# A change to a kernel

A Trainium2 kernel in raw Bass. Each change is traced through the code before it is run; then its result is given, and at the end why.

## The inputs

The reference program's inputs, by name, type and shape:

~~~text
x: float32 [1, 512, 512]
ctx_1024: float32 [1, 8192, 512]
L0_xattn_Wq: float32 [512, 512]
L0_xattn_bq: float32 [512]
L0_xattn_Wk: float32 [512, 512]
L0_xattn_bk: float32 [512]
L0_xattn_Wv: float32 [512, 512]
L0_xattn_bv: float32 [512]
L0_xattn_Wo: float32 [512, 512]
L0_xattn_bo: float32 [512]
L0_attn_mask: int32 [4, 1024]
L0_attn_Wq: float32 [512, 512]
L0_attn_bq: float32 [512]
L0_attn_Wk: float32 [512, 512]
L0_attn_bk: float32 [512]
L0_attn_Wv: float32 [512, 512]
L0_attn_bv: float32 [512]
L0_attn_Wo: float32 [512, 512]
L0_attn_bo: float32 [512]
L0_ffn_router_w: float32 [8, 512]
L0_ffn_router_b: float32 [8]
L0_ffn_expert_weights: float32 [8, 512, 512]
~~~

## The kernel

This version passes the check below. Parts that the changes do not touch are left out, as marked.

~~~python
import math
from contextlib import ExitStack
import numpy as np
import concourse.bass as bass
from concourse import mybir
F32 = mybir.dt.float32
F32R = mybir.dt.float32r
U32 = mybir.dt.uint32
ACT = mybir.ActivationFunctionType
ALU = mybir.AluOpType
AX = mybir.AxisListType
P = 128
S = 512
D = 512
C = D // P
KEYS = 8192
H = 16
HD = D // H
KB = 512
BLOCKS = KEYS // KB
KT = KEYS // P
EPS = 1e-5
QUADS = KT // 4
SLOTS = 16
AHEAD = 8
PV_LAG = 2
UNITS = C * (KEYS // 512)
PARTS = UNITS + 1
BANKS = 3
LOADS = 4
OWNER = "BABAPBABAPBAPBAP"
POOL_QUADS = [q for q in range(QUADS) if OWNER[q] in "AB"]
VEC_QUADS = [q for q in range(QUADS) if OWNER[q] == "A"]
PE_QUADS = [q for q in range(QUADS) if OWNER[q] == "P"]
class Chain:
    def __init__(self, eng, sem):
        self.eng, self.sem, self.n = eng, sem, 0
    def __call__(self, instruction):
        self.n += 1
        instruction.then_inc(self.sem, 1)
        self.eng.wait_ge(self.sem, self.n)
def norm_on_vector(dve, link, x4, xn, stats, mv, rstd, var_ready, std_ready, xn_ready, n):
    for t in range(C):
        link(dve.bn_stats(stats[:, t, :], x4[:, t, :]))
    for t in range(C):
        link(dve.bn_aggr(mv[:, t, :], stats[:, t, :]))
    dve.tensor_scalar(rstd[:, 0:C], mv[:, :, 1], EPS, None, ALU.add).then_inc(var_ready, 1)
    dve.wait_ge(std_ready, n)
    link(dve.reciprocal(rstd[:, 2 * C:3 * C], rstd[:, C:2 * C]))
    for t in range(C):
        dve.tensor_scalar(xn[:, t, :], x4[:, t, :], mv[:, t, 0:1],
                          rstd[:, 2 * C + t:2 * C + t + 1], ALU.subtract, ALU.mult).then_inc(xn_ready, 1)
def project_context(nc, ins, scratch, ident, ones, stacks, maxima, room):
# ... lines 54 to 56 left out
    with ExitStack() as ctx:
        def sb(name, shape, dt=F32):
            return ctx.enter_context(nc.sbuf_tensor(name, shape, dt))
        def sem(name):
            return ctx.enter_context(nc.semaphore(name))
        whi = sb("whi", [P, 2, C, D], F32R)
        wlo = sb("wlo", [P, 2, C, D], F32R)
# ... lines 64 to 71 left out
        stats = sb("stats", [P, C, 6])
        mv = sb("mv", [P, C, 2])
        rstd = sb("rstd", [P, 3 * C])
        bank = [ctx.enter_context(nc.psum_tensor(f"proj{j}", [P, 512], F32)) for j in range(8)]
        first_in = [sem(f"first_in{c}") for c in range(C)]
        first_hi, first_lo = sem("first_hi"), sem("first_lo")
        x_in, wv_in, wq_in, bias_in, ident_done = sem("x_in"), sem("wv_in"), sem("wq_in"), sem("bias_in"), sem("ident_done")
        ctx_in = sem("ctx_in")
        wv_hi, wv_lo, chi_done, clo_done = sem("wv_hi"), sem("wv_lo"), sem("chi_done"), sem("clo_done")
        var_ready, std_ready, xn_ready, xnT_psum, xnT_ready = sem("var_ready"), sem("std_ready"), sem("xn_ready"), sem("xnT_psum"), sem("xnT_ready")
# ... lines 82 to 87 left out
        vec = sem("vec_chain")
# ... lines 89 to 158 left out
        def _(pool):
# ... lines 160 to 162 left out
            pool.affine_select(out=ident[:, :], in_=ident[:, :], compare_op=ALU.not_equal, fill=1.0,
                               base=0, pattern=[[-1, P]], channel_multiplier=1).then_inc(ident_done, 1)
# ... lines 165 to 222 left out
        def _(dve):
            link = Chain(dve, vec)
# ... lines 225 to 289 left out
        def _(pe):
# ... lines 291 to 306 left out
            def values(b, u, first, tiles=range(C)):
                for t in tiles:
                    if t >= 2:
                        pe.wait_ge(va_done, 2 * b + t - 1)
                    elif not first:
                        pe.wait_ge(vv_done, 2 * (b - 1) + t + 1)
                    for c in range(C):
                        for x, w, n in ((chi, whi, 0), (chi, wlo, 1), (clo, whi, 2)):
                            m = pe.matmul(bank[4 + t % 2][:, :], x[:, u, c, t * P:(t + 1) * P], w[:, 1, c, :],
                                          start=c == 0 and n == 0, stop=c == C - 1 and n == 2)
                    m.then_inc(proj_done, 1)
# ... lines 318 to 373 left out
    return sum(2 for k in VEC_QUADS if k <= q) - 1
def attend(nc, scratch, ident, ones, stacks, maxima, o_part, den_d):
# ... lines 376 to 378 left out
    with ExitStack() as ctx:
        def sb(name, shape, dt=F32):
            return ctx.enter_context(nc.sbuf_tensor(name, shape, dt))
        def ps(name, shape):
            return ctx.enter_context(nc.psum_tensor(name, shape, F32))
        def sem(name):
            return ctx.enter_context(nc.semaphore(name))
# ... lines 386 to 402 left out
        def _(sp):
            def rows(h):
# ... lines 405 to 446 left out
        def _(pe):
# ... lines 448 to 474 left out
            def values(i, u, h, q, first):
# ... lines 476 to 489 left out
                if q == QUADS - 1:
                    pe.wait_ge(pool_added, pool_adds(QUADS) * (h + 1))
                    pe.wait_ge(vec_added, vec_adds(QUADS) * (h + 1))
# ... lines 493 to 495 left out
            def pair(i, first, last):
                for u in range(2):
                    h = 2 * i + u
                    exps, parts_done = KT * h, [PARTS * (h + d) for d in (1, 2)]
                    for q in range(QUADS):
                        for j, (d, n) in enumerate(units_beside(q)):
                            scores(i, u, h, exps, 4 * q + j, first)
                            if not last or u + d < 2:
                                unit(i + (u + d) // 2, (u + d) % 2, h + d, parts_done[d - 1], n)
                            if n == 1 and not (last and u == 1):
                                turn((u + d - 1) % 2, h + d - 1)
                            if j != 1:
                                continue
                            if q >= PV_LAG:
                                values(i, u, h, q - PV_LAG, first and u == 0)
                            elif u == 1:
                                values(i, 0, h - 1, q + QUADS - PV_LAG, first)
                            elif not first:
                                values(i - 1, 1, h - 1, q + QUADS - PV_LAG, False)
            pair(0, True, False)
            with pe.Fori(1, H // 2 - 1) as i:
                pair(i, False, False)
            pair(H // 2 - 1, False, True)
            pe.wait_ge(exp_done, KT * H)
            for q in range(QUADS - PV_LAG, QUADS):
                values(H // 2 - 1, 1, H - 1, q, False)
        @block.vector
        def _(dve):
            def unit(u, h, base, n):
                dve.wait_ge(p1_ready, base + n + 1)
# ... lines 526 to 532 left out
            def add(u, h, q, j, first):
                total, done = vec_adds(QUADS), vec_adds(q) - 2 + j - 2
                tiles = [prob[:, (4 * q + k) % SLOTS, :] for k in range(4)]
                if q == VEC_QUADS[0]:
                    if j == 2:
                        dve.wait_ge(exp_done, KT * h + 4 * q + 4)
                        if not first:
                            dve.wait_ge(den_done, h - 1)
                        dve.tensor_tensor(vec_sum[:, u, :], tiles[2], tiles[3], ALU.add).then_inc(vec_added, 1)
                    return
                dve.wait_ge(exp_done, KT * h + 4 * q + j + 1)
                dve.wait_ge(vec_added, total * h + done)
                dve.tensor_tensor(vec_sum[:, u, :], tiles[j], vec_sum[:, u, :], ALU.add).then_inc(vec_added, 1)
# ... lines 546 to 560 left out
        def _(pool):
            def add(u, h, q, first):
                total, done = pool_adds(QUADS), pool_adds(q) - 1 - (OWNER[q] == "B")
                two = prob[:, (4 * q) % SLOTS:(4 * q) % SLOTS + 4, :].rearrange("p (a b) n -> p a (b n)", a=2)
                if q == POOL_QUADS[0]:
                    pool.wait_ge(exp_done, KT * h + 4 * q + 4)
                    if not first:
                        pool.wait_ge(den_done, h - 1)
                    pool.tensor_tensor(pool_sum[:, u, :], two[:, 0], two[:, 1], ALU.add).then_inc(pool_added, 1)
                else:
                    for a in range(1 + (OWNER[q] == "B")):
                        pool.wait_ge(exp_done, KT * h + 4 * q + 2 * a + 2)
                        pool.wait_ge(pool_added, total * h + done + a)
                        pool.tensor_tensor(pool_sum[:, u, :], two[:, a], pool_sum[:, u, :], ALU.add).then_inc(pool_added, 1)
# ... lines 575 to 577 left out
            with pool.Fori(1, H // 2) as i:
                for u in range(2):
                    for q in POOL_QUADS:
                        add(u, 2 * i + u, q, False)
        @block.scalar
        def _(act):
            def exponentials(u, h, q, js, first):
                for j in js:
                    k = 4 * q + j
                    if j == 0:
                        back, at = (0, q - 4) if q >= 4 else (1, q - 4 + QUADS)
                        if not (first and u == 0 and back):
                            act.wait_ge(pv_done, QUADS * (h - back) + at + 1)
                            if at in POOL_QUADS:
                                act.wait_ge(pool_added, pool_adds(QUADS) * (h - back) + pool_adds(at))
                            if at in VEC_QUADS:
                                act.wait_ge(vec_added, vec_adds(QUADS) * (h - back) + vec_adds(at))
                    act.wait_ge(score_ready, KT * h + k + 1)
                    act.activation(prob[:, k % SLOTS, :], score[bank_of(u, k)][:, :], ACT.Exp, scale=1.0 / math.sqrt(HD)).then_inc(exp_done, 1)
            def copy_turn(u, h):
                act.wait_ge(turned, h + 1)
                act.activation(q2[KS:KM, u, :], pass1[bank_of(1 - u, 2)][0:1, 0:S], ACT.Copy, scale=-1.0).then_inc(turn_copied, 1)
            def evacuate(u, h, first):
                act.wait_ge(pv_done, QUADS * (h + 1))
                act.activation(o_part[:, bass.ds(h, 1), :].rearrange("p h n -> p (h n)"), out_ps[:, :], ACT.Copy).then_inc(o_evac, 1)
# ... lines 603 to 605 left out
                act.activation(den_sb[:, u, :], den_ps[:, :], ACT.Copy).then_inc(den_evac, 1)
            def pair(i, first, last):
                for u in range(2):
                    h = 2 * i + u
                    for q in range(QUADS):
# ... lines 611 to 614 left out
                        exponentials(u, h, q, (2, 3), first)
                        if q == PV_LAG - 1 and not (first and u == 0):
                            evacuate((u + 1) % 2, h - 1, first)
            pair(0, True, False)
            with act.Fori(1, H // 2 - 1) as i:
                pair(i, False, False)
            pair(H // 2 - 1, False, True)
# ... lines 622 to 657 stand in the diff
        rstd = sb("rstd3", [P, 3 * C])
        pr = sb("pr", [P, C, E])
        top = sb("top", [P, C, 8])
        topi = sb("topi", [P, C, 8], U32)
        topf = sb("topf", [P, C, 8])
        small = sb("small", [P, 8, C])
        coef = sb("coef", [P, C, E])
# ... lines 665 to 821 stand in the diff
                    act.wait_ge(att_mul, g - 1)
# ... lines 823 to 889 stand in the diff
            dve.wait_ge(exps, C)
            link(dve.reciprocal(small[:, 2, :], small[:, 1, :]))
            for t in range(C):
                link(dve.tensor_scalar(pr[:, t, :], pr[:, t, :], small[:, 2, t:t + 1], None, ALU.mult))
            for t in range(C):
                link(dve.max(top[:, t, :], pr[:, t, :]))
# ... lines 896 to 924 left out
def perceiver(nc, ins, out):
# ... lines 926 to 929 left out
    v_d = nc.dram_tensor("values", (H, P, BLOCKS, C * HD), F32, kind="Internal").ap()
    den_d = nc.dram_tensor("denominators", (4, H, S), F32, kind="Internal").ap()
    scratch = (khi_d, klo_d, qhi_d, qlo_d, v_d)
    with ExitStack() as ctx:
        ident = ctx.enter_context(nc.sbuf_tensor("ident", [P, P], F32))
        ones = ctx.enter_context(nc.sbuf_tensor("ones", [P, P], F32))
        o_part = ctx.enter_context(nc.sbuf_tensor("o_part", [P, H, S], F32))
# ... lines 937 to 946 left out
def kernel(**inputs):
# ... lines 948 to 950 left out
    def column(b):
        return b.reshape(C, P).T
    arrays = {
        "x": a["x"][0], "ctxT": a["ctx_1024"][0].T,
        "xWq": a["L0_xattn_Wq"], "xWk": a["L0_xattn_Wk"], "xWv": a["L0_xattn_Wv"], "xWo": a["L0_xattn_Wo"],
        "xbq_col": column(a["L0_xattn_bq"]), "xbk_col": column(a["L0_xattn_bk"]),
# ... lines 957 to 963 stand in the diff
    arrays = {f"in_{k}": np.ascontiguousarray(v) for k, v in arrays.items()}
    ins = {k[3:]: nc.dram_tensor(k, v.shape, mybir.dt.from_np(v.dtype), kind="ExternalInput").ap() for k, v in arrays.items()}
    out = nc.dram_tensor("out", (S, D), F32, kind="ExternalOutput").ap()
    perceiver(nc, ins, out)
    r = run_bass_kernel_spmd(nc, [arrays], core_ids=[0])
    return r.results[0]["out"].reshape(1, S, D)
~~~

## The check

Each version is built for the chip and then run in the instruction-level simulator with its race detector on. The run must end, and the outputs must be finite and agree with the reference within bounds. A version can fail by a data race, a semaphore race, a deadlock, NaN or inf, wrong values, a read of memory that it has not written, or a refusal by the build. The simulator fills memory that was never written with NaN and refuses most reads of bytes that still belong to an earlier tile.

## Change 1, to the kernel above

~~~diff
--- before.py
+++ after.py
@@ -622,36 +622,48 @@
             evacuate(1, H - 1, False)
 def finish(nc, ins, out, ident, ones, o_part, den_d):
     E = ins["experts"].shape[0]
+    LINEAR_Q, LINEAR_K, LINEAR_V, LINEAR_O, EXPERTS = 1, 2, 3, 4, 5
+    WEIGHTS = EXPERTS + E
+    RING = 3
     with ExitStack() as ctx:
         def sb(name, shape, dt=F32):
             return ctx.enter_context(nc.sbuf_tensor(name, shape, dt))
         def sem(name):
             return ctx.enter_context(nc.semaphore(name))
-        W = sb("w_small", [P, 4, C, D])
-        RING = 4
-        ex = sb("experts_sb", [P, RING, C, D])
+        raw = sb("w_raw", [P, RING, C, D])
+        whi = sb("w_high", [P, 2, C, D], F32R)
+        wlo = sb("w_low", [P, 2, C, D], F32R)
         x4 = sb("res", [P, C, D])
         xn = sb("xn3", [P, C, D])
-        xnT = sb("xnT3", [P, C, S])
-        attT = sb("attT", [P, C, S])
-        qT = sb("qT", [P, C, S])
-        kT = sb("kT", [P, C, S])
-        v = sb("v_lin", [P, C, D])
-        widths = [S - t * P for t in range(C)]
-        starts = [sum(widths[:t]) for t in range(C)]
-        A = sb("masked", [P, 4, sum(widths)])
+        xhi = sb("xnT_high", [P, C, S], F32R)
+        xlo = sb("xnT_low", [P, C, S], F32R)
+        att = sb("att", [P, C, S])
+        ahi = sb("att_high", [P, C, S], F32R)
+        alo = sb("att_low", [P, C, S], F32R)
+        qT, kT, v, kk = (o_part[:, j * C:(j + 1) * C, :] for j in range(4))
+        masked = sb("masked", [P, 2, 4, S])
+        state = sb("state", [P, 2, C, P])
         tmp = sb("tmp", [P, 2, S])
-        tmp2 = sb("tmp2", [P, 2, S])
+        up = sb("up", [P, 2, S])
+        down = sb("down", [P, 2, S])
+        rec = sb("rec", [P, 2, S])
         den64 = sb("den64", [4 * H, S])
         rden = sb("rden", [H, S])
         sel16 = sb("sel16", [4 * H, H])
         sel32 = sb("sel32", [P, HD])
         spread = sb("spread", [H, C, P])
-        mask = sb("mask", [P, S])
+        mask = sb("mask", [P, 4, P])
+        diag = sb("diag", [P, 4, P])
         cols = sb("bias_cols", [P, 3, C])
         rows = sb("bias_rows", [1, 3, D])
+        BR = HD + 1
+        brow = sb("bias_split", [BR, 3, D], F32R)
+        brow_ones = sb("bias_ones", [BR, P], F32R)
         rw = sb("router", [P, C, E])
-        rbias = sb("router_bias", [1, E])
+        rwhi = sb("router_high", [P, C, E], F32R)
+        rwlo = sb("router_low", [P, C, E], F32R)
+        rbias = sb("router_bias", [E, 1])
+        lgT = sb("logitsT", [E, S])
         iota = sb("iota", [P, E])
         stats = sb("stats3", [P, C, 6])
         mv = sb("mv3", [P, C, 2])
@@ -665,157 +677,252 @@
         coef2 = sb("coef2", [P, C, E])
         bank = [ctx.enter_context(nc.psum_tensor(f"fin{j}", [P, 512], F32)) for j in range(8)]
         consts, den_in, x_in, biases_in = sem("consts"), sem("den_in"), sem("x3_in"), sem("biases_in")
-        w_in = [sem(f"w3_in{j}") for j in range(5)]
-        ex_in = [sem(f"ex_in{j}") for j in range(RING)]
-        pe_done, act_done, vec = sem("pe_done"), sem("act_done"), sem("vec_chain3")
-        den16_ps, rden_ready, spread_ps, spread_sb, o_sum, att_mul, att_ready = (sem(n) for n in (
-            "den16_ps", "rden_ready", "spread_ps", "spread_sb", "o_sum", "att_mul", "att_ready"))
-        wo_ps, res_ready = sem("wo_ps"), sem("res_ready")
-        var_ready, std_ready, xn_ready, xnT_ps, xnT_ready = (sem(n) for n in ("var3", "std3", "xn3_ready", "xnT3_ps", "xnT3_ready"))
-        qk_ps, neg_ready, elu_parts, qk_ready, v_ps, v_ready = (sem(n) for n in ("qk_ps", "neg_ready", "elu_parts", "qk_ready", "v_ps", "v3_ready"))
-        a_ps, a_ready, lin_ps, den_plus, lin_ready = (sem(n) for n in ("a_ps", "a_ready", "lin_ps", "den_plus", "lin_ready"))
-        logit_ps, negmax, exps, coef_ready, y_ps, y_added, stored = (sem(n) for n in (
-            "logit_ps", "negmax", "exps", "coef_ready", "y_ps", "y_added", "stored"))
-        CONSTS = 1 + 4 + 1 + 4 + 1 + 1 + 1 + 1 + 1
+        raw_in = [sem(f"raw_in{j}") for j in range(RING)]
+        w_hi, w_lo = sem("w_hi"), sem("w_lo")
+        rows_hi, rows_lo, router_hi, router_lo = sem("rows_hi"), sem("rows_lo"), sem("router_hi"), sem("router_lo")
+        vec, pool_vec, act_done = sem("vec_chain3"), sem("pool_chain3"), sem("act_done")
+        den16_ps, rden_ready, spread_ps, spread_sb, o_sum, att_mul, ahi_ready, alo_ready = (sem(n) for n in (
+            "den16_ps", "rden_ready", "spread_ps", "spread_sb", "o_sum", "att_mul", "ahi_ready", "alo_ready"))
+        alo_first = sem("alo_first")
+        wo_ps, added = sem("wo_ps"), sem("added")
+        var_ready, std_ready, xn_ready, xT_ps, xhi_ready, xlo_ready = (sem(n) for n in ("var3", "std3", "xn3_ready", "xT_ps", "xhi_ready", "xlo_ready"))
+        qk_ps, neg_ready, elu_parts, qk_ready, v_ps, v_ready, kk_ps, kk_ready = (sem(n) for n in (
+            "qk_ps", "neg_ready", "elu_parts", "qk_ready", "v_ps", "v3_ready", "kk_ps", "kk_ready"))
+        a_ps, a_ready, lin_ps, lin_out, rec_ready, state_ps, state_ready = (sem(n) for n in (
+            "a_ps", "a_ready", "lin_ps", "lin_out", "rec_ready", "state_ps", "state_ready"))
+        rt_ps, lgT_ready, logit_ps, negmax, exps, y_ps, y_added, stored = (sem(n) for n in (
+            "rt_ps", "lgT_ready", "logit_ps", "negmax", "exps", "y_ps", "y_added", "stored"))
+        CONSTS = 1 + 4 + 1 + 4 + 1 + 1 + 3 + 2 + 1 + 2
         block = ctx.enter_context(nc.Block())
         def chunks(a):
             return a.rearrange("(c p) n -> p c n", p=P)
+        def tokens(t):
+            return slice(t * P, (t + 1) * P)
         @block.sync
         def _(sp):
+            weights = [ins[n] for n in ("xWo", "aWq", "aWk", "aWv", "aWo")] + [ins["experts"][e] for e in range(E)]
+            def load(w):
+                if w >= RING:
+                    sp.wait_ge(w_lo, w - RING + 1)
+                sp.dma_start(raw[:, w % RING], chunks(weights[w])).then_inc(raw_in[w % RING], 16)
             sp.dma_start(den64[:, :], den_d.rearrange("j h n -> (j h) n")).then_inc(den_in, 16)
-            sp.dma_start(W[:, 0], chunks(ins["xWo"])).then_inc(w_in[0], 16)
-            sp.dma_start(x4[:, :, :], chunks(ins["x"])).then_inc(x_in, 16)
+            load(0)
             sp.dma_start(cols[:, :, :], ins["bias_cols"]).then_inc(biases_in, 16)
             sp.dma_start(rows[:, :, :], ins["bias_rows"]).then_inc(biases_in, 16)
             sp.dma_start(rbias[:, :], ins["router_b"]).then_inc(biases_in, 16)
             sp.dma_start(rw[:, :, :], chunks(ins["router_wT"])).then_inc(biases_in, 16)
-            for j, name in enumerate(("aWq", "aWk", "aWv")):
-                sp.dma_start(W[:, 1 + j], chunks(ins[name])).then_inc(w_in[1 + j], 16)
-            for e in range(RING):
-                sp.dma_start(ex[:, e], chunks(ins["experts"][e])).then_inc(ex_in[e], 16)
-            sp.wait_ge(wo_ps, C)
-            sp.dma_start(W[:, 0], chunks(ins["aWo"])).then_inc(w_in[4], 16)
-            for e in range(RING, E):
-                sp.wait_ge(y_ps, C * (e - RING + 1))
-                sp.dma_start(ex[:, e % RING], chunks(ins["experts"][e])).then_inc(ex_in[e % RING], 16)
+            sp.dma_start(x4[:, :, :], chunks(ins["x"])).then_inc(x_in, 16)
+            for w in range(1, WEIGHTS):
+                load(w)
             for t in range(C):
                 sp.wait_ge(y_added, C * (E - 1) + t + 1)
-                sp.dma_start(out[t * P:(t + 1) * P, :], x4[:, t, :]).then_inc(stored, 16)
+                sp.dma_start(out[tokens(t), :], x4[:, t, :]).then_inc(stored, 16)
             sp.wait_ge(stored, 16 * C)
         @block.gpsimd
         def _(pool):
             link = Chain(pool, consts)
+            link(pool.memset(sel32[:, :], 0.0))
+            for j in range(4):
+                link(pool.affine_select(out=sel32[:, :], in_=sel32[:, :], compare_op=ALU.not_equal, fill=1.0,
+                                        base=-HD * j, pattern=[[-1, HD]], channel_multiplier=1))
             link(pool.memset(sel16[:, :], 0.0))
             for j in range(4):
                 link(pool.affine_select(out=sel16[:, :], in_=sel16[:, :], compare_op=ALU.not_equal, fill=1.0,
                                         base=-H * j, pattern=[[-1, H]], channel_multiplier=1))
-            link(pool.memset(sel32[:, :], 0.0))
-            for j in range(4):
-                link(pool.affine_select(out=sel32[:, :], in_=sel32[:, :], compare_op=ALU.not_equal, fill=1.0,
-                                        base=-HD * j, pattern=[[-1, HD]], channel_multiplier=1))
             link(pool.memset(spread[:, :, :], 0.0))
             sp_v = spread[:, :, :].rearrange("h c (l d) -> h c l d", d=HD)
             link(pool.affine_select(out=sp_v, in_=sp_v, compare_op=ALU.not_equal, fill=1.0,
                                     base=0, pattern=[[-4, C], [-1, 4], [0, HD]], channel_multiplier=1))
-            link(pool.memset(mask[:, :], 1.0))
-            link(pool.affine_select(out=mask[:, :], in_=mask[:, :], compare_op=ALU.is_ge, fill=0.0,
-                                    base=0, pattern=[[1, S]], channel_multiplier=-1))
+            link(pool.memset(brow[:, :, :].bitcast(F32), 0.0))
+            link(pool.memset(brow_ones[:, :].bitcast(F32), 1.0))
+            link(pool.memset(diag[:, :, :], 1.0))
+            d_v = diag[:, :, :].rearrange("p a (j d) -> p a j d", d=HD)
+            link(pool.affine_select(out=d_v, in_=d_v, compare_op=ALU.is_ge, fill=0.0,
+                                    base=0, pattern=[[0, 4], [-HD, 4], [0, HD]], channel_multiplier=1))
+            link(pool.affine_select(out=d_v, in_=d_v, compare_op=ALU.is_ge, fill=0.0,
+                                    base=HD - 1, pattern=[[0, 4], [HD, 4], [0, HD]], channel_multiplier=-1))
+            link(pool.memset(mask[:, :, :], 1.0))
+            link(pool.affine_select(out=mask[:, :, :], in_=mask[:, :, :], compare_op=ALU.is_ge, fill=0.0,
+                                    base=0, pattern=[[0, 4], [1, P]], channel_multiplier=-1))
             link(pool.iota(iota[:, :], pattern=[[1, E]], base=0, channel_multiplier=0,
                            allow_small_or_imprecise_dtypes=True))
-        def norm_transpose(pe, n):
+            def split_low(w):
+                pool.wait_ge(w_hi, w + 1)
+                pool.tensor_tensor(wlo[:, w % 2], raw[:, w % RING], whi[:, w % 2].bitcast(F32), ALU.subtract).then_inc(w_lo, 1)
+            for w in range(EXPERTS + 1):
+                split_low(w)
+            vlink = Chain(pool, pool_vec)
             for c in range(C):
-                pe.wait_ge(xn_ready, C * n)
-                for t in range(C):
-                    m = pe.transpose(bank[c][:, t * P:(t + 1) * P], xn[:, t, c * P:(c + 1) * P], ident[:, :])
-                m.then_inc(xnT_ps, 1)
-            pe.wait_ge(xnT_ready, C * n)
-        def out_projection(pe, n):
-            for t in range(C):
-                for c in range(C):
-                    pe.matmul(bank[4 + t][:, :], attT[:, c, t * P:(t + 1) * P], W[:, 0, c, :], start=c == 0, stop=False)
-                pe.matmul(bank[4 + t][:, :], ones[0:1, :], rows[0:1, 2 * n, :], start=False, stop=True).then_inc(wo_ps, 1)
+                pool.wait_ge(rec_ready, c + 1)
+                a = att[:, :, tokens(c)]
+                vlink(pool.tensor_tensor(a, up[:, c % 2, :].rearrange("p (g n) -> p g n", g=C),
+                                         rec[:, c % 2, :].rearrange("p (g n) -> p g n", g=C), ALU.mult))
+                pool.wait_ge(ahi_ready, C + c + 1)
+                pool.tensor_tensor(alo[:, :, tokens(c)], a, ahi[:, :, tokens(c)].bitcast(F32), ALU.subtract).then_inc(alo_ready, 1)
+            for w in range(EXPERTS + 1, WEIGHTS):
+                split_low(w)
         @block.tensor
         def _(pe):
-            pe.wait_ge(consts, CONSTS)
-            pe.wait_ge(den_in, 16)
-            pe.matmul(bank[0][0:H, :], sel16[:, :], den64[:, :], start=True, stop=True).then_inc(den16_ps, 1)
+            TERMS = ((0, 0), (0, 1), (1, 0))
+            def out_projection(t, b, w, row):
+                for c in range(C):
+                    for n, (i, j) in enumerate(TERMS):
+                        pe.matmul(bank[b][:, :], (ahi, alo)[i][:, c, tokens(t)], (whi, wlo)[j][:, w % 2, c, :],
+                                  start=c == 0 and n == 0, stop=False)
+                pe.matmul(bank[b][:, :], brow_ones[:, :], brow[:, row, :], start=False, stop=True).then_inc(wo_ps, 1)
+            def transpose(t, b, n):
+                pe.wait_ge(xn_ready, C * n + t + 1)
+                for c in range(C):
+                    m = pe.transpose(bank[b][:, tokens(c)], xn[:, t, tokens(c)], ident[:, :])
+                m.then_inc(xT_ps, 1)
+            pe.wait_ge(consts, 5)
             for g in range(C):
                 for l in range(4):
                     m = pe.matmul(bank[4 + g][l * HD:(l + 1) * HD, :], sel32[:, :], o_part[:, 4 * g + l, :], start=True, stop=True)
                 m.then_inc(o_sum, 1)
+            pe.wait_ge(consts, CONSTS)
+            pe.wait_ge(den_in, 16)
+            pe.matmul(bank[0][0:H, :], sel16[:, :], den64[:, :], start=True, stop=True).then_inc(den16_ps, 1)
             pe.wait_ge(rden_ready, 1)
             for g in range(C):
                 pe.matmul(bank[g][:, :], spread[:, g, :], rden[:, :], start=True, stop=True).then_inc(spread_ps, 1)
-            pe.wait_ge(att_ready, C)
-            pe.wait_ge(w_in[0], 16)
-            pe.wait_ge(biases_in, 64)
-            out_projection(pe, 0)
-            norm_transpose(pe, 1)
+            pe.wait_ge(rows_lo, 1)
+            pe.wait_ge(alo_first, C)
+            pe.wait_ge(w_lo, 1)
+            out_projection(0, 4, 0, 0)
+            out_projection(1, 5, 0, 0)
+            transpose(0, 0, 0)
+            out_projection(2, 6, 0, 0)
+            transpose(1, 1, 0)
+            out_projection(3, 7, 0, 0)
+            transpose(2, 2, 0)
+            transpose(3, 3, 0)
+            pe.wait_ge(xlo_ready, C)
             for k in range(2):
-                pe.wait_ge(w_in[1 + k], 16)
+                w = LINEAR_Q + k
+                pe.wait_ge(w_lo, w + 1)
                 for g in range(C):
-                    b = 4 * (1 - k) + g
                     for c in range(C):
-                        m = pe.matmul(bank[b][:, :], W[:, 1 + k, c, g * P:(g + 1) * P], xnT[:, c, :], start=c == 0, stop=c == C - 1)
+                        for n, (i, j) in enumerate(TERMS):
+                            m = pe.matmul(bank[4 * k + g][:, :], (whi, wlo)[j][:, w % 2, c, tokens(g)], (xhi, xlo)[i][:, c, :],
+                                          start=c == 0 and n == 0, stop=c == C - 1 and n == 2)
                     m.then_inc(qk_ps, 1)
-            pe.wait_ge(w_in[3], 16)
+            pe.wait_ge(w_lo, LINEAR_V + 1)
             for t in range(C):
                 pe.wait_ge(elu_parts, t + 1)
                 for c in range(C):
-                    pe.matmul(bank[4 + t][:, :], xnT[:, c, t * P:(t + 1) * P], W[:, 3, c, :], start=c == 0, stop=False)
-                pe.matmul(bank[4 + t][:, :], ones[0:1, :], rows[0:1, 1, :], start=False, stop=True).then_inc(v_ps, 1)
+                    for n, (i, j) in enumerate(TERMS):
+                        pe.matmul(bank[t][:, :], (xhi, xlo)[i][:, c, tokens(t)], (whi, wlo)[j][:, LINEAR_V % 2, c, :],
+                                  start=c == 0 and n == 0, stop=False)
+                pe.matmul(bank[t][:, :], brow_ones[:, :], brow[:, 1, :], start=False, stop=True).then_inc(v_ps, 1)
             pe.wait_ge(qk_ready, 2 * C)
-            n = 0
-            for g in range(C):
+            for t in range(C):
+                for g in range(C):
+                    m = pe.transpose(bank[4 + t][:, tokens(g)], kT[:, g, tokens(t)], ident[:, :])
+                m.then_inc(kk_ps, 1)
+            def causal_scores(c):
                 for l in range(4):
                     r = slice(l * HD, (l + 1) * HD)
-                    for t in range(C):
-                        if n >= 4:
-                            pe.wait_ge(a_ready, n - 3)
-                        pe.matmul(bank[n % 4][:, 0:widths[t]], kT[r, g, t * P:(t + 1) * P], qT[r, g, t * P:],
-                                  start=True, stop=True).then_inc(a_ps, 1)
-                        n += 1
-                pe.wait_ge(v_ready, C)
-                pe.wait_ge(a_ready, 16 * (g + 1))
-                if g >= 2:
-                    pe.wait_ge(lin_ready, g - 1)
-                up, down = bank[4 + 2 * (g % 2)], bank[5 + 2 * (g % 2)]
-                for t in range(C):
-                    for ps, w in ((up, v), (down, None)):
+                    if c == 0:
+                        pe.wait_ge(v_ready, l + 1)
+                    else:
+                        pe.wait_ge(a_ready, 4 * (c - 1) + l + 1)
+                    for g in range(C):
+                        m = pe.matmul(bank[l][:, tokens(g)], kT[r, g, tokens(c)], qT[r, g, tokens(c)], start=True, stop=True)
+                    m.then_inc(a_ps, 1)
+            def sums(c):
+                if c == 0:
+                    pe.wait_ge(kk_ready, C)
+                else:
+                    pe.wait_ge(lin_out, c)
+                    pe.wait_ge(state_ready, 2 * c)
+                pe.wait_ge(a_ready, 4 * (c + 1))
+                for g in range(C):
+                    for b, w in ((4, v), (5, None)):
                         for l in range(4):
-                            lhs = ones[:, 0:HD] if w is None else w[:, t, (4 * g + l) * HD:(4 * g + l + 1) * HD]
-                            m = pe.matmul(ps[l * HD:(l + 1) * HD, t * P:], lhs, A[:, l, starts[t]:starts[t] + widths[t]],
-                                          start=t == 0, stop=t == C - 1)
+                            lhs = ones[:, 0:HD] if w is None else w[:, c, (4 * g + l) * HD:(4 * g + l + 1) * HD]
+                            m = pe.matmul(bank[b][l * HD:(l + 1) * HD, tokens(g)], lhs, masked[:, c % 2, l, tokens(g)],
+                                          start=True, stop=c == 0)
+                    if c:
+                        for j in range(2):
+                            m = pe.matmul(bank[4 + j][:, tokens(g)], state[:, j, g, :], qT[:, g, tokens(c)], start=False, stop=True)
                 m.then_inc(lin_ps, 1)
-            pe.wait_ge(lin_ready, C)
-            pe.wait_ge(w_in[4], 16)
-            out_projection(pe, 1)
-            norm_transpose(pe, 2)
-            for t in range(C):
-                for c in range(C):
-                    pe.matmul(bank[7][:, t * E:(t + 1) * E], xnT[:, c, t * P:(t + 1) * P], rw[:, c, :],
-                              start=t == 0 and c == 0, stop=False, skip_group_check=True)
-                m = pe.matmul(bank[7][:, t * E:(t + 1) * E], ones[0:1, :], rbias[0:1, :], start=False, stop=t == C - 1, skip_group_check=True)
-            m.then_inc(logit_ps, 1)
+                if c < C - 1:
+                    for j in range(2):
+                        for g in range(C):
+                            m = pe.matmul(bank[6 + j][:, tokens(g)], kk[:, c, tokens(g)], (v[:, c, tokens(g)], ones[:, :])[j],
+                                          start=c == 0 and g == 0, stop=True, skip_group_check=True)
+                        m.then_inc(state_ps, 1)
+            def linear_projection(t, b):
+                pe.wait_ge(alo_ready, t + 1)
+                pe.wait_ge(w_lo, LINEAR_O + 1)
+                out_projection(t, b, LINEAR_O, 2)
+            causal_scores(0)
+            sums(0)
+            causal_scores(1)
+            sums(1)
+            pe.wait_ge(a_ready, 4 * 2)
+            linear_projection(0, 3)
+            pe.wait_ge(added, C + 1)
+            causal_scores(2)
+            sums(2)
+            linear_projection(1, 3)
+            pe.wait_ge(added, C + 2)
+            causal_scores(3)
+            sums(3)
+            pe.wait_ge(a_ready, 4 * C)
+            transpose(0, 0, 1)
+            linear_projection(2, 3)
+            transpose(1, 1, 1)
+            pe.wait_ge(state_ready, 2 * (C - 1))
+            linear_projection(3, 6)
+            transpose(2, 2, 1)
+            transpose(3, 7, 1)
+            pe.wait_ge(router_lo, 1)
+            pe.wait_ge(xlo_ready, 2 * C)
+            for c in range(C):
+                for n, (i, j) in enumerate(TERMS):
+                    m = pe.matmul(bank[7][0:E, :], (rwhi, rwlo)[j][:, c, :], (xhi, xlo)[i][:, c, :],
+                                  start=c == 0 and n == 0, stop=c == C - 1 and n == 2)
+            m.then_inc(rt_ps, 1)
             n = 0
             for e in range(E):
-                pe.wait_ge(ex_in[e % RING], 16 * (e // RING + 1))
+                w = EXPERTS + e
+                pe.wait_ge(w_lo, w + 1)
                 for t in range(C):
                     if n >= 7:
                         pe.wait_ge(y_added, n - 6)
+                    elif n == 3:
+                        pe.wait_ge(added, 2 * C)
                     for c in range(C):
-                        m = pe.matmul(bank[n % 7][:, :], xnT[:, c, t * P:(t + 1) * P], ex[:, e % RING, c, :], start=c == 0, stop=c == C - 1)
+                        for k, (i, j) in enumerate(TERMS):
+                            m = pe.matmul(bank[n % 7][:, :], (xhi, xlo)[i][:, c, tokens(t)], (whi, wlo)[j][:, w % 2, c, :],
+                                          start=c == 0 and k == 0, stop=c == C - 1 and k == 2)
                     m.then_inc(y_ps, 1)
                     n += 1
+                    if n == 1:
+                        pe.wait_ge(lgT_ready, 1)
+                        for k in range(C):
+                            m = pe.transpose(bank[7][:, k * E:(k + 1) * E], lgT[:, tokens(k)], ident[0:E, 0:E])
+                        m.then_inc(logit_ps, 1)
         @block.scalar
         def _(act):
-            def norm_scalar(n):
-                act.wait_ge(var_ready, n)
-                act.activation(rstd[:, C:2 * C], rstd[:, 0:C], ACT.Sqrt).then_inc(std_ready, 1)
-                for c in range(C):
-                    act.wait_ge(xnT_ps, C * (n - 1) + c + 1)
-                    act.activation(xnT[:, c, :], bank[c][:, :], ACT.Copy).then_inc(xnT_ready, 1)
+            def split_high(w, free=None, count=0):
+                act.wait_ge(raw_in[w % RING], 16 * (w // RING + 1))
+                if free is not None:
+                    act.wait_ge(free, count)
+                act.activation(whi[:, w % 2], raw[:, w % RING], ACT.Copy).then_inc(w_hi, 1)
+            def root(t, n):
+                act.wait_ge(var_ready, C * n + t + 1)
+                act.activation(rstd[:, C + t:C + t + 1], rstd[:, t:t + 1], ACT.Sqrt).then_inc(std_ready, 1)
+            def transposed(t, b, n):
+                act.wait_ge(xT_ps, C * n + t + 1)
+                act.activation(xhi[:, :, tokens(t)], bank[b][:, :].rearrange("p (c n) -> p c n", c=C), ACT.Copy).then_inc(xhi_ready, 1)
+            split_high(0)
             act.wait_ge(biases_in, 64)
+            act.wait_ge(consts, CONSTS)
+            act.activation(brow[0:1, :, :], rows[:, :, :], ACT.Copy).then_inc(rows_hi, 1)
+            act.activation(rwhi[:, :, :], rw[:, :, :], ACT.Copy).then_inc(router_hi, 1)
             for g in range(C):
                 act.wait_ge(spread_ps, g + 1)
                 if g >= 2:
@@ -823,67 +930,169 @@
                 act.activation(tmp[:, g % 2, :], bank[g][:, :], ACT.Copy).then_inc(spread_sb, 1)
             for g in range(C):
                 act.wait_ge(att_mul, g + 1)
-                act.activation(attT[:, g, :], attT[:, g, :], ACT.Identity, bias=cols[:, 0, g:g + 1]).then_inc(att_ready, 1)
-            norm_scalar(1)
+                act.activation(ahi[:, g, :], att[:, g, :], ACT.Identity, bias=cols[:, 0, g:g + 1]).then_inc(ahi_ready, 1)
+            split_high(1)
+            root(0, 0)
+            root(1, 0)
+            transposed(0, 0, 0)
+            root(2, 0)
+            transposed(1, 1, 0)
+            root(3, 0)
+            transposed(2, 2, 0)
+            transposed(3, 3, 0)
             for n in range(2 * C):
                 k, g = n // C, n % C
+                if g == 0:
+                    split_high(LINEAR_K + k, (wo_ps, qk_ps)[k], C)
                 act.wait_ge(neg_ready, n + 1)
                 act.activation(tmp[:, n % 2, :], tmp[:, n % 2, :], ACT.Exp).then_inc(act_done, 1)
-                act.wait_ge(qk_ps, n + 1)
-                act.activation((qT, kT)[k][:, g, :], bank[4 * (1 - k) + g][:, :], ACT.Relu, bias=cols[:, 1 + k, g:g + 1]).then_inc(elu_parts, 1)
+                act.activation((qT, kT)[k][:, g, :], bank[n][:, :], ACT.Relu, bias=cols[:, 1 + k, g:g + 1]).then_inc(elu_parts, 1)
+            split_high(LINEAR_O, qk_ps, 2 * C)
             for t in range(C):
                 act.wait_ge(v_ps, t + 1)
-                act.activation(v[:, t, :], bank[4 + t][:, :], ACT.Copy).then_inc(v_ready, 1)
-            for g in range(C):
-                act.wait_ge(lin_ps, g + 1)
-                if g >= 2:
-                    act.wait_ge(lin_ready, g - 1)
-                act.activation(tmp[:, g % 2, :], bank[5 + 2 * (g % 2)][:, :], ACT.Copy, bias=1e-6).then_inc(den_plus, 1)
-            norm_scalar(2)
+                act.activation(v[:, t, :], bank[t][:, :], ACT.Copy).then_inc(v_ready, 1)
+            for t in range(C):
+                act.wait_ge(kk_ps, t + 1)
+                act.activation(kk[:, t, :], bank[4 + t][:, :], ACT.Copy).then_inc(kk_ready, 1)
+            split_high(EXPERTS, v_ps, C)
+            def sums_out(c):
+                act.wait_ge(lin_ps, c + 1)
+                if c >= 2:
+                    act.wait_ge(ahi_ready, C + c - 1)
+                act.activation(down[:, c % 2, :], bank[5][:, :], ACT.Copy, bias=1e-6).then_inc(act_done, 1)
+                act.activation(up[:, c % 2, :], bank[4][:, :], ACT.Copy).then_inc(lin_out, 1)
+            def high(c):
+                act.wait_ge(pool_vec, c + 1)
+                act.activation(ahi[:, :, tokens(c)], att[:, :, tokens(c)], ACT.Copy).then_inc(ahi_ready, 1)
+            sums_out(0)
+            high(0)
+            sums_out(1)
+            high(1)
+            root(0, 1)
+            sums_out(2)
+            high(2)
+            root(1, 1)
+            sums_out(3)
+            high(3)
+            transposed(0, 0, 1)
+            root(2, 1)
+            transposed(1, 1, 1)
+            root(3, 1)
+            transposed(2, 2, 1)
+            transposed(3, 7, 1)
+            split_high(EXPERTS + 1, wo_ps, 2 * C)
+            act.wait_ge(rt_ps, 1)
+            act.activation(lgT[:, :], bank[7][0:E, :], ACT.Identity, bias=rbias[:, 0:1]).then_inc(lgT_ready, 1)
             act.wait_ge(negmax, 1)
             for t in range(C):
                 act.activation(pr[:, t, :], bank[7][:, t * E:(t + 1) * E], ACT.Exp, bias=small[:, 0, t:t + 1],
                                accum_out=small[:, 1, t:t + 1]).then_inc(exps, 1)
+            for e in range(2, E):
+                split_high(EXPERTS + e, y_ps, C * (e - 1))
         @block.vector
         def _(dve):
             link = Chain(dve, vec)
+            def add(t, b, n):
+                dve.wait_ge(wo_ps, C * n + t + 1)
+                dve.tensor_tensor(x4[:, t, :], bank[b][:, :], x4[:, t, :], ALU.add).then_inc(added, 1)
+            def norm(t, n):
+                dve.wait_ge(added, C * n + t + 1)
+                link(dve.bn_stats(stats[:, t, :], x4[:, t, :]))
+                link(dve.bn_aggr(mv[:, t, :], stats[:, t, :]))
+                dve.tensor_scalar(rstd[:, t:t + 1], mv[:, t, 1:2], EPS, None, ALU.add).then_inc(var_ready, 1)
+                dve.wait_ge(std_ready, C * n + t + 1)
+                link(dve.reciprocal(rstd[:, 2 * C + t:2 * C + t + 1], rstd[:, C + t:C + t + 1]))
+                if n:
+                    dve.wait_ge(xT_ps, C)
+                dve.tensor_scalar(xn[:, t, :], x4[:, t, :], mv[:, t, 0:1], rstd[:, 2 * C + t:2 * C + t + 1],
+                                  ALU.subtract, ALU.mult).then_inc(xn_ready, 1)
+            def transposed_low(t, b, n):
+                dve.wait_ge(xhi_ready, C * n + t + 1)
+                dve.tensor_tensor(xlo[:, :, tokens(t)], bank[b][:, :].rearrange("p (c n) -> p c n", c=C),
+                                  xhi[:, :, tokens(t)].bitcast(F32), ALU.subtract).then_inc(xlo_ready, 1)
             dve.wait_ge(den16_ps, 1)
             dve.reciprocal(rden[:, :], bank[0][0:H, :]).then_inc(rden_ready, 1)
+            dve.wait_ge(rows_hi, 1)
+            dve.tensor_tensor(brow[HD:BR, :, :], rows[:, :, :], brow[0:1, :, :].bitcast(F32), ALU.subtract).then_inc(rows_lo, 1)
+            dve.wait_ge(router_hi, 1)
+            dve.tensor_tensor(rwlo[:, :, :], rw[:, :, :], rwhi[:, :, :].bitcast(F32), ALU.subtract).then_inc(router_lo, 1)
             for g in range(C):
                 dve.wait_ge(spread_sb, g + 1)
                 dve.wait_ge(o_sum, g + 1)
-                dve.tensor_tensor(attT[:, g, :], bank[4 + g][:, :], tmp[:, g % 2, :], ALU.mult).then_inc(att_mul, 1)
-            def residual(n):
-                for t in range(C):
-                    dve.wait_ge(wo_ps, C * n + t + 1)
-                    link(dve.tensor_tensor(x4[:, t, :], bank[4 + t][:, :], x4[:, t, :], ALU.add))
-                norm_on_vector(dve, link, x4, xn, stats, mv, rstd, var_ready, std_ready, xn_ready, n + 1)
+                dve.tensor_tensor(att[:, g, :], bank[4 + g][:, :], tmp[:, g % 2, :], ALU.mult).then_inc(att_mul, 1)
+            for g in range(C):
+                dve.wait_ge(ahi_ready, g + 1)
+                dve.scalar_tensor_tensor(alo[:, g, :], att[:, g, :], cols[:, 0, g:g + 1], ahi[:, g, :].bitcast(F32),
+                                         ALU.add, ALU.subtract).then_inc(alo_first, 1)
             dve.wait_ge(x_in, 16)
-            residual(0)
+            add(0, 4, 0)
+            norm(0, 0)
+            add(1, 5, 0)
+            norm(1, 0)
+            transposed_low(0, 0, 0)
+            add(2, 6, 0)
+            norm(2, 0)
+            transposed_low(1, 1, 0)
+            add(3, 7, 0)
+            norm(3, 0)
+            transposed_low(2, 2, 0)
+            transposed_low(3, 3, 0)
             for n in range(2 * C):
                 k, g = n // C, n % C
                 dve.wait_ge(qk_ps, n + 1)
                 if n >= 2:
                     dve.wait_ge(qk_ready, n - 1)
-                dve.tensor_scalar(tmp[:, n % 2, :], bank[4 * (1 - k) + g][:, :], cols[:, 1 + k, g:g + 1], 0.0, ALU.add, ALU.min).then_inc(neg_ready, 1)
+                dve.tensor_scalar(tmp[:, n % 2, :], bank[n][:, :], cols[:, 1 + k, g:g + 1], 0.0, ALU.add, ALU.min).then_inc(neg_ready, 1)
                 dve.wait_ge(act_done, n + 1)
                 dve.wait_ge(elu_parts, n + 1)
                 dst = (qT, kT)[k][:, g, :]
                 dve.tensor_tensor(dst, dst, tmp[:, n % 2, :], ALU.add).then_inc(qk_ready, 1)
-            n = 0
-            for g in range(C):
-                for l in range(4):
-                    for t in range(C):
-                        dve.wait_ge(a_ps, n + 1)
-                        if g >= 1:
-                            dve.wait_ge(lin_ps, g)
-                        dve.tensor_tensor(A[:, l, starts[t]:starts[t] + widths[t]], bank[n % 4][:, 0:widths[t]],
-                                          mask[:, 0:widths[t]], ALU.mult).then_inc(a_ready, 1)
-                        n += 1
-                dve.wait_ge(den_plus, g + 1)
-                link(dve.reciprocal(tmp2[:, g % 2, :], tmp[:, g % 2, :]))
-                dve.tensor_tensor(attT[:, g, :], bank[4 + 2 * (g % 2)][:, :], tmp2[:, g % 2, :], ALU.mult).then_inc(lin_ready, 1)
-            residual(1)
+            def apply_mask(c, l):
+                dve.wait_ge(a_ps, 4 * c + l + 1)
+                if c >= 2:
+                    dve.wait_ge(lin_ps, c - 1)
+                dve.tensor_tensor(masked[:, c % 2, l, :], bank[l][:, :], mask[:, :, :].rearrange("p a n -> p (a n)"),
+                                  ALU.mult).then_inc(a_ready, 1)
+            def invert(c, g):
+                dve.wait_ge(act_done, 2 * C + c + 1)
+                if c >= 2:
+                    dve.wait_ge(pool_vec, c - 1)
+                m = dve.reciprocal(rec[:, c % 2, tokens(g)], down[:, c % 2, tokens(g)])
+                if g == C - 1:
+                    m.then_inc(rec_ready, 1)
+            def keep_state(c):
+                for j in range(2):
+                    dve.wait_ge(state_ps, 2 * c + j + 1)
+                    dve.tensor_tensor(state[:, j], bank[6 + j][:, :].rearrange("p (g n) -> p g n", g=C), diag[:, :, :],
+                                      ALU.mult).then_inc(state_ready, 1)
+            for l in range(4):
+                apply_mask(0, l)
+            keep_state(0)
+            for l in range(4):
+                apply_mask(1, l)
+                invert(0, l)
+            keep_state(1)
+            add(0, 3, 1)
+            for l in range(4):
+                apply_mask(2, l)
+                invert(1, l)
+            keep_state(2)
+            norm(0, 1)
+            add(1, 3, 1)
+            for l in range(4):
+                apply_mask(3, l)
+                invert(2, l)
+            norm(1, 1)
+            for l in range(4):
+                invert(3, l)
+            transposed_low(0, 0, 1)
+            add(2, 3, 1)
+            norm(2, 1)
+            transposed_low(1, 1, 1)
+            add(3, 6, 1)
+            norm(3, 1)
+            transposed_low(2, 2, 1)
+            transposed_low(3, 7, 1)
             dve.wait_ge(logit_ps, 1)
             logits = bank[7][:, 0:C * E].rearrange("p (t e) -> p t e", e=E)
             dve.tensor_reduce(small[:, 0, :], logits, AX.X, ALU.max, negate=True).then_inc(negmax, 1)
@@ -957,7 +1166,7 @@
         "aWq": a["L0_attn_Wq"], "aWk": a["L0_attn_Wk"], "aWv": a["L0_attn_Wv"], "aWo": a["L0_attn_Wo"],
         "bias_cols": np.stack([column(a[n]) for n in ("L0_xattn_bv", "L0_attn_bq", "L0_attn_bk")], axis=1),
         "bias_rows": np.stack([a[n] for n in ("L0_xattn_bo", "L0_attn_bv", "L0_attn_bo")])[None],
-        "router_wT": a["L0_ffn_router_w"].T, "router_b": a["L0_ffn_router_b"][None],
+        "router_wT": a["L0_ffn_router_w"].T, "router_b": a["L0_ffn_router_b"][:, None],
         "experts": a["L0_ffn_expert_weights"],
     }
     nc = bacc.Bacc("TRN2", target_bir_lowering=False, num_devices=1)
~~~

### Trace

**Step 1. The diff in order.**
- Hunk 1: new weight staging. `raw` has 3 slots; `whi`/`wlo` are F32R with 2 slots; `xhi/xlo` and `ahi/alo` are F32R. `qT, kT, v, kk` become views of `o_part`. New buffers: `masked`, `state`, `up`, `down`, `rec`, `diag`, `brow`, `brow_ones`, router splits, `lgT`.
- Hunk 2: new semaphores; CONSTS; SP load ring; Pool constants, low halves and a multiply; PE chunked causal attention on banks 0-7; ACT high halves.
- Hunk 3: ACT and DVE streams rewritten around `sums_out`, `high`, `invert`, `keep_state`, `norm`.
- Hunk 4: `router_b` becomes [E, 1].

**Step 2. Space.** In bytes per partition: ident, ones and o_part take 33792. Raw adds 24576 and whi+wlo 32768, giving 91136. Seven 8192 tensors give 148480. Masked 16384 and state 4096 give 168960. Tmp, up, down and rec add 16384, giving 185344. Den64, rden, sel16, sel32 and spread add 6336 (191680). Mask and diag add 4096 (195776). Cols, rows, brow and brow_ones add 12848 (208624). LgT adds 2048 (210672). If E is 8 the small tensors add about 1500, near 212164, against about 208 KiB. The perceiver allocations in lines 937-946 are not printed, so this stays tight but shows no overflow.

**Step 3. Pool constants.** Sel32 makes 5 increments, sel16 brings 10, spread 12, brow and brow_ones 14, diag 17, mask 19, iota 20. CONSTS = 1+4+1+4+1+1+3+2+1+2 = 20. PE waits 5 before using `sel32`, which now comes first. The counts agree.

**Step 4. Bias rows.** `brow` has 33 partitions: ACT writes row 0 after CONSTS and DVE writes row 32, a quadrant start, after `rows_hi`. Both DVE inputs start at partition 0. Rows 1-31 are the memset's zeros. PE waits `rows_lo` 1. The F32R memsets go through `.bitcast(F32)`; the Trainium skill does not say whether a builder objects to that.

**Step 5. Weight ring.** Is any slot overwritten early?
- w=2 waits `wo_ps` 4 (w=0 read); w=3 waits `qk_ps` 4; w=4 waits `qk_ps` 8.
- w=5 waits `v_ps` 4; w=6 waits `wo_ps` 8; w=7 waits `y_ps` 4.
- Raw slot w%3 reloads only after `w_lo` w-2, hence after Pool subtracted w-3, which itself followed ACT's `w_hi`.

Every reuse follows its last reader.

**Step 6. The `o_part` aliases.** The first write of `qT` is ACT's Relu at n=0. ACT has waited `att_mul` 4, and DVE waited `o_sum` 4 before that, so PE has finished reading `o_part`. This aliasing is ordered.

**Step 7. First half banks.** Transposes go to banks 0-3, and DVE reads each only after `xhi_ready`, so ACT and DVE do not meet there. PE waits `xlo_ready` 4 before q writes 0-3; k writes 4-7 after DVE's adds. V reuses bank t after `elu_parts` t+1. Kk uses 4-7 after `qk_ready` 8. No collision appears.

**Step 8. Causal chunks on PE.** Each l uses its own row tile and its own bank l. In `sums(1)`, each 32-partition start on banks 4/5 is followed for the same g by the state matmul with `start=False`; the next g's start clears bits only after g is complete. Banks 6/7 start once at c=0, g=0, and later g find clear bits and overwrite. At c=1 they accumulate, after `state_ready` 2. `state` is rewritten after `state_ps` 3 and 4, which follow the matmuls that read it, and matmuls complete in program order. The arithmetic and the PSUM flags hold.

**Step 9. Slots of `masked`, `down`, `rec`.** `apply_mask(2, l)` waits `lin_ps` 1. `sums_out(2)` waits `ahi_ready` 5, which follows `pool_vec` 1, hence Pool's reads of `up[0]` and `rec[0]`, and `rec_ready` 1, hence DVE's reads of `down[0]`. `invert(2, g)` waits `pool_vec` 1. The overwrites are guarded.

**Step 10. Who guards the first read of `up`?** ACT writes in this order:
`act.activation(down[...]...).then_inc(act_done, 1)`, then `act.activation(up[...], bank[4]...).then_inc(lin_out, 1)`.
Pool runs `pool.wait_ge(rec_ready, c + 1)` and then multiplies `up[:, c % 2, :]` by `rec`.
- `rec_ready` 1 comes from `invert(0, 3)` on DVE, which waits `act_done` 9. That is the `down` copy, issued before `up`.
- Could DVE inherit `lin_out` 1 another way? `invert(0, 3)` follows `apply_mask(1, 3)`, which waits `a_ps` 8. PE gives that in `causal_scores(1)`, whose waits are `a_ready` 1..4. The `lin_out` 1 wait stands in `sums(1)`, after it.
- Could Pool inherit it otherwise? Its previous wait is `w_hi` 6, from `split_high(EXPERTS, ...)`, which ACT issues before `sums_out(0)`.

So for c=0 nothing orders ACT's write of `up[0]` before Pool's read.

**Step 11. Other trips.** For c=1, `invert(1, 3)` follows `apply_mask(2, 3)` and `a_ps` 12. PE has then passed only `lin_out` 1, while c=1 needs 2. For c=3, `invert(3, 3)` rests on `act_done` 12, again the `down` copy, while `up[1]` needs `lin_out` 4. The same hole appears on the last trip. The later `high(c)` is after `up` on ACT, but it waits for Pool's multiply, so it cannot order that read. Sequential issue on ACT gives Pool no completion of the second copy.

**Step 12. Deadlock and tail.** DVE's `norm(0, 1)` needs `std_ready` 5 from `root(0, 1)`, after `high(1)`, which needs `rec_ready` 2, already given by `invert(1, 3)`. `norm(1, 1)` needs `high(2)` and `rec_ready` 3, given just before. PE's projections need `alo_ready` 1..4, all reachable. Router logits use bank 7 after `xlo_ready` 8, and its transposes wait `lgT_ready`. Expert n=4 on bank 4 follows `alo_ready` 4, hence `high(3)`, hence ACT's `up` copy. No cycle is visible. The final DVE lines 896-924 are left out.

**Step 13. Weighing.** The unordered ACT write and Pool read of `up` exist in all four chunks, independent of timing values. A detector of unordered accesses should meet this at c=0, before any output comparison. If the late copy lost physically, stale or unwritten `up` would give NaN or wrong values, but the race ranks first. Tight space and the F32R memset are lesser, possible refusals. The forecast is a data race on `up`.

Verdict before the run: it fails with a data race (chance of passing: 6 in 100).

### Result

The version failed with a data race.

~~~text
RaceCondition: Single-core race (core 0)
READ(up) without proper synchronization with prior op WRITE(up) which is Activation instruction #1251, but this READ is only synchronized with Activation instructions through #1250.
Prior Instruction I-8440 : ACT Activation out=[dt.float32@up_set:[[1024, 128], [1, 512]]] in=[dt.float32@fin4_set:[[512, 128], [1, 512]], 0, 1, 0] func=ActivationFunctionType.Copy  update:S[lin_out]++1
Current Instruction I-7245 :  PL TensorTensor wait:S[rec_ready]>=1 out=[dt.float32@att_set:[[2048, 128], [512, 4], [1, 128]]] in=[dt.float32@up_set:[[1024, 128], [1, 512]], dt.float32@rec_set:[[1024, 128], [1, 512]]] op=AluOpType.mult  update:S[pool_chain3]++1
~~~

## Trying a fix

Step 10 found it; Step 11 extends it to later chunks. The message's READ is Pool's multiply behind `rec_ready` 1, reaching Activation #1250, the `down` copy; `up` is #1251, announced by `lin_out`. Pool must wait for that count itself; swapping ACT's copies would leave bank 5 unguarded in `sums`.

~~~diff
--- before.py
+++ after.py
@@ -755,4 +755,5 @@
             for c in range(C):
                 pool.wait_ge(rec_ready, c + 1)
+                pool.wait_ge(lin_out, c + 1)
                 a = att[:, :, tokens(c)]
                 vlink(pool.tensor_tensor(a, up[:, c % 2, :].rearrange("p (g n) -> p g n", g=C),
~~~

`lin_out` rises once per chunk with the `up` copy, so count c + 1 covers each of the four reads. ACT issues that copy before `high(c)`, the only ACT step that waits for Pool's multiply of the same chunk, so no cycle arises. All increments come from ACT in order. No space is added. The remaining risk is a second fault in the projections, router or unprinted vector tail that the first stop hid. Chance of passing: 80 in 100.

The patched version passed the check.

The pass confirms that the fault was Pool's missing wait on the `up` copy, and no second fault of the checked kinds showed; the patched version was not run on a chip. The patch cures the fault and adds little order: DVE's reciprocals still run beside the copy, and the change is kept whole. Another place is ACT: copy `up` first, and let the `down` copy after it carry `act_done`. The try was wrong that this swap would leave bank 5 unguarded. For c of 1 or more, `sums(c)` also waits for `a_ready` 4 * (c + 1), and DVE gives that count in `apply_mask(c, 3)`, after `invert(c - 1, 0)` has waited for the `act_done` of the previous chunk's `down` copy.

## Why change 1 failed

The deciding rule, from the message and the Trainium skill's account of engines synchronised only through semaphores, is that a wait on one increment does not cover the same engine's next instruction. Before the change DVE multiplied straight from PSUM, behind `den_plus`, so no SBUF copy of the numerator needed a wait.

By the skill, unsynchronised engines sharing memory are a real hazard, so a chip is exposed. Whether the copy would actually lose there is not run.

The trace in hindsight. The forecast was right, and steps 10 and 11 decided it. Recounted: CONSTS 20, the listed space near 212164 bytes for E = 8, and `a_ps` 8 and 12 all hold. The build gave a program that ran, which settles the doubts of steps 2 and 4 on space and on the F32R memsets. Step 2 rested on lines 937-946, left out. Step 12 left the final DVE lines open; the patched version's pass shows no fault of the checked kinds there. The holes in the later chunks in step 11 were not reached by the message; the patch's wait stands in the loop and closes them too.

To carry over. When one engine fills two buffers with separate increments and a third engine takes over the consuming operation, check that its waits cover the later increment too. A signal derived from the earlier fill does not by itself cover the later one.
